# A change to a kernel

A Trainium2 kernel in raw Bass. Each change is traced through the code before it is run; then its result is given, and at the end why.

## The inputs

From the reference program:

~~~python
kernel_name = 'mk_flamingo_gated_d1_seqx_r8_3654a6'
~~~

The reference program's inputs, by name, type and shape:

~~~text
x: float32 [8, 128, 256]
ctx_2048: float32 [8, 128, 256]
g_xattn: float32 [1]
g_ffn: float32 [1]
L0_xattn_w: float32 [256]
L0_xattn_u: float32 [256]
L0_ffn_SU_ug: float32 [256]
L0_ffn_SU_dp: float32 [1024]
L0_ffn_Wscale_ug: float32 [2048]
L0_ffn_Wscale_dp: float32 [256]
L0_ffn_W_up: float32 [1024, 256]
L0_ffn_W_gate: float32 [1024, 256]
L0_ffn_W_down: float32 [256, 1024]
~~~

## The kernel

This version passes the check below. Parts that the changes do not touch are left out, as marked.

~~~python
from contextlib import ExitStack
import concourse.bass as bass
from concourse import mybir
F32 = mybir.dt.float32
F32R = mybir.dt.float32r
ALU = mybir.AluOpType
ACT = mybir.ActivationFunctionType
P = 128
NB = 8
C = 256
INTER = 1024
CT = C // P
JT = INTER // P
GB = 2
NG = NB // GB
GT = GB * P
GROUPS = ((0,), (1,), (2,), (3,))
LAST = len(GROUPS) - 1
SLOTS = len(GROUPS) * JT
EPS = 1e-5
C_MAX, C_MIN = 56.0, -50.0
M_NEG, M_POS = 0.45, 0.05
SCALE_DP = INTER ** -0.5
V_W, V_U, V_SUG, V_SDP, V_SUP, V_SGATE, V_WDP, V_GATE = 0, 2, 4, 6, 14, 22, 30, 32
NV = 34
WARM = GT
NBANKS = 4
LAG = 6
WHOLE = (0, 1)
HELD = (0, 1)
RING = 4
NM = JT // 2
PE_STAGES = {
    -1: [("warm", 9), ("keys", 0), ("warm", 2), ("w", 0), ("center", 0), ("warm", 2), ("w_rest", 0), ("x_part", 0), ("w", 1), ("w", 2), ("keys", 1),
        ("w_rest", 1), ("w", 3), ("warm", 2), ("y_part", 0), ("w_rest", 2), ("ones", 0), ("w_rest", 3), ("keys", 2)],
    1: [("keys", 3)],
    2: [("m", 0), ("m", 1)],
    3: [("m", 2)],
    4: [("fwht", 1), ("m", 3)],
    5: [("ones", 1)],
    11: [("fwht", 2)],
    12: [("ones", 2)],
    19: [("fwht", 3)],
    21: [("ones", 3)],
}
ACT_STAGES = {
    -1: [("setup", 0), ("own", 0), ("decay", 0), ("keys", 0), ("ratio", 0), ("signs", 0), ("w_hi", 0), ("center", 0), ("recip", 0), ("w_lo", 0), ("w_hi", 1),
        ("w_hi", 2), ("w_lo", 1), ("w_hi", 4), ("keys", 1), ("w_hi", 3), ("w_hi", 5), ("square", 0), ("rstd2", 0), ("norm1", 2), ("f_hi", 0),
        ("w_lo", 2), ("keys", 2), ("w_lo", 3), ("recip", 1), ("keys", 3)],
    0: [("m_hi", 0)],
    1: [("m_hi", 1), ("w_hi", 6)],
    2: [("m_hi", 2), ("w_hi", 7)],
    4: [("square", 1), ("m_hi", 3)],
    5: [("exp_block", (("recip", 2), ("rstd2", 1))), ("f_hi", 1)],
    9: [("x_hi", 2)],
    11: [("square", 2)],
    12: [("exp_block", (("recip", 3), ("rstd2", 2))), ("f_hi", 2)],
    17: [("x_hi", 3)],
    19: [("square", 3)],
    20: [("exp_block", (("rstd2", 3),))],
    21: [("f_hi", 3)],
}
DVE_STAGES = {
    -1: [("stats1", 0), ("setup_rows", 0), ("norm1", 0), ("setup_shift", 0), ("stats1", 1), ("scan_a", 0), ("mix_den", 0),
        ("av", 0), ("scan_av", 0), ("mix_num", 0), ("estimate", 0), ("newton", 0), ("stats1", 2), ("stats1", 3),
        ("scan_a", 1), ("root", 0), ("f_scaled", 0), ("mix_den", 1), ("f_lo", 0), ("av", 1), ("scan_av", 1), ("mix_num", 1),
        ("outs", 0), ("estimate", 1), ("newton", 1), ("x1", 1)],
    0: [("m_lo", 0)],
    1: [("m_lo", 1), ("scan_a", 2)],
    2: [("mix_den", 2), ("m_lo", 2)],
    3: [("scan_av", 2)],
    4: [("m_lo", 3), ("mix_num", 2)],
    5: [("root", 1), ("f_scaled", 1), ("f_lo", 1), ("scan_a", 3), ("estimate", 2)],
    7: [("newton", 2), ("x1", 2)],
    8: [("mix_den", 3), ("scan_av", 3), ("mix_num", 3), ("x_lo", 2)],
    12: [("root", 2), ("f_scaled", 2), ("f_lo", 2)],
    15: [("estimate", 3)],
    16: [("newton", 3), ("x1", 3), ("x_lo", 3)],
    20: [("root", 3), ("f_scaled", 3)],
    21: [("f_lo", 3)],
}
POOL_STAGES = {
    -1: [("rstd1", 0), ("rstd1", 1), ("norm1", 1), ("fly", 0), ("error", 0), ("fly", 1), ("fly", 2), ("rstd1", 2), ("fly", 3), ("rstd1", 3),
        ("fly", 4), ("norm1", 3), ("fly", 6), ("fly", 5), ("fly", 7), ("error", 1), ("w_lo", 4), ("w_lo", 5)],
    1: [("av", 2), ("w_lo", 6)],
    2: [("w_lo", 7), ("av", 3)],
    4: [("x1_first", 0)],
    6: [("error", 2)],
    9: [("sum", 2)],
    11: [("error", 3)],
    18: [("sum", 3)],
}
def stages(table):
    return [item for q in range(-1, SLOTS) for item in table.get(q, [])]
def places(table, name):
    return [g for n, g in stages(table) if n == name]
def group(q):
    return q // JT
def width(q):
    return GT * len(GROUPS[group(q)])
FILLS = []
# ... lines 102 to 105 left out
INDEX = {item: n for n, item in enumerate(FILLS)}
HALVES = [item for item in FILLS if item[0] in ("gate", "up")]
FILLED = {item: n + 1 for n, item in enumerate(HALVES)}
W_HI, M_HI = (places(ACT_STAGES, n) for n in ("w_hi", "m_hi"))
W_FULL, W_REST = (places(PE_STAGES, n) for n in ("w", "w_rest"))
X_HI = places(ACT_STAGES, "x_hi")
M_FULL = places(PE_STAGES, "m")
SHARED = ("norm1", "av", "error", "w_lo", "m_lo", "fly", "x_lo")
ON_DVE = {n: places(DVE_STAGES, n) for n in SHARED}
ON_POOL = {n: places(POOL_STAGES, n) for n in SHARED}
ON_ACT = {n: places(ACT_STAGES, n) for n in SHARED}
def build(nc, x, xt, ct, rows, consts, weights, w_down, out):
    with ExitStack() as stack:
        def sb(name, shape, dt=F32):
            return stack.enter_context(nc.sbuf_tensor(name, shape, dt))
        def bank(name):
            return stack.enter_context(nc.psum_tensor(name, [P, 512], F32))
        def sem(name):
            return stack.enter_context(nc.semaphore(name))
        X = sb("X", [P, NB, C])
        XT = sb("XT", [P, NG, CT, GT])
        V = sb("V", [P, NG, CT, GB, P])
        VR = sb("VR", [1, C])
        HI = sb("HI", [P, 3 * P + NV])
        STEP = sb("STEP", [P, GT])
        STEPR = sb("STEPR", [P, GT], F32R)
        WPLUS = sb("WPLUS", [P, C], F32R)
        TG = sb("TG", [P, 2])
        DEC, SUMU, CUR, RATIO, MPOS, NEGM, OUTS = (sb(n, [P, CT]) for n in ("DEC", "SUMU", "CUR", "RATIO", "MPOS", "NEGM", "OUTS"))
        NHALF = sb("NHALF", [P, GB])
        EPSC = sb("EPSC", [P, 1])
        ONES = sb("ONES", [P, P])
        MEAN, OWN = (sb(n, [P, P], F32R) for n in ("MEAN", "OWN"))
        GG = sb("GG", [P, CT, CT, P], F32R)
        AT = sb("AT", [P, CT, CT, P], F32R)
        D0 = sb("D0", [P, CT, GB, P])
        ALPHA = sb("ALPHA", [P, JT])
        WN = sb("WN", [P, 2, JT, C])
        WTH = sb("WTH", [P, 2, JT, CT, P], F32R)
        WTL = sb("WTL", [P, 2, JT, CT, P], F32R)
        DN = sb("DN", [P, JT, C])
        NI = sb("NI", [P, P], F32R)
        DB = sb("DB", [P, JT, C])
        MH = sb("MH", [P, JT, C], F32R)
        ML = sb("ML", [P, JT, C], F32R)
        BS1 = sb("BS1", [P, NB, 6])
        MV1 = sb("MV1", [P, NB, 2])
        VE1, RS1, NM1, NMR = (sb(n, [P, NB]) for n in ("VE1", "RS1", "NM1", "NMR"))
        EA = sb("EA", [P, NG - len(HELD), CT, GB, P])
        SQ = sb("SQ", [P, CT * GT + 1])
        SP_ = sb("SP_", [P, CT * GT + 1])
        YT = sb("YT", [P, CT, GT])
        DEN, R0 = (sb(n, [P, 2, CT, GB, P]) for n in ("DEN", "R0"))
        XH = sb("XH", [P, CT, GT], F32R)
        XL = sb("XL", [P, CT, GT], F32R)
        FSQ = sb("FSQ", [P, CT, GT])
        FSUM = sb("FSUM", [P, GT])
        RR, RB = (sb(n, [P, GT]) for n in ("RR", "RB"))
        FN = sb("FN", [P, CT, GT])
        FH = sb("FH", [P, NG, CT, GT], F32R)
        FL = sb("FL", [P, NG, CT, GT], F32R)
        S = sb("S", [P, RING * GT])
        H = sb("H", [P, RING * GT])
        HH = sb("HH", [P, JT, 2 * GT], F32R)
        HL = sb("HL", [P, JT, 2 * GT], F32R)
        UG = [bank(f"UG{i}") for i in range(NBANKS)]
        OD = bank("OD")
        KZ = bank("KZ")
        FX = bank("FX")
        VB = bank("VB")
        HAD, NEG, IDENT, VT = HI[:, 0:P], HI[:, P:2 * P], HI[:, 2 * P:3 * P], HI[:, 3 * P:3 * P + NV]
# ... lines 177 to 179 left out
        const_in, row_in, down_in, stored = (sem(n) for n in ("const_in", "row_in", "down_in", "stored"))
        w_in = {(m, h): sem(f"w{m}{h}_in") for m in range(2) for h in range(2)}
        steps_set, plus_clear, pads, d_clear, half, eps_set, ones_set, own_set = (sem(n) for n in (
            "steps_set", "plus_clear", "pads", "d_clear", "half", "eps_set", "ones_set", "own_set"))
        tanh_gate, decay_low, c_ready, m_ready, ratio_ready, decay_set, alpha, outs = (sem(n) for n in (
            "tanh_gate", "decay_low", "c_ready", "m_ready", "ratio_ready", "decay_set", "alpha", "outs"))
        signs, wplus, steps_r, centers, at_ready = (sem(n) for n in (
            "signs", "wplus", "steps_r", "centers", "at_ready"))
        filled, m_full, m_hi, w_full, w_hi, w_left, ni_ready = (sem(n) for n in (
            "filled", "m_full", "m_hi", "w_full", "w_hi", "w_left", "ni_ready"))
        by_dve, by_pool, by_act = ({n: sem(f"{n}_{e}") for n in SHARED} for e in ("dve", "pool", "act"))
        stats1, mv1, ve1, nm1, rstd1, shifted, k_turned, a_ready = (sem(n) for n in (
            "stats1", "mv1", "ve1", "nm1", "rstd1", "shifted", "k_turned", "a_ready"))
        scanned_a, scanned_v, den_ready, av_ready, num_ready = (sem(n) for n in ("scanned_a", "scanned_v", "den_ready", "av_ready", "num_ready"))
        ln_ready, r0_ready, y0_ready, y_ready = (sem(n) for n in ("ln_ready", "r0_ready", "y0_ready", "y_ready"))
        x1_first, x1_ready, x_hi, f_full, squared, summed, v_full, log_ready, rr_ready = (sem(n) for n in (
            "x1_first", "x1_ready", "x_hi", "f_full", "squared", "summed", "v_full", "log_ready", "rr_ready"))
        e_ready, f_scaled, f_hi, f_lo = (sem(n) for n in ("e_ready", "f_scaled", "f_hi", "f_lo"))
        silu_ready, h_ready, h_hi, h_lo, down_full, out_ready = (sem(n) for n in (
            "silu_ready", "h_ready", "h_hi", "h_lo", "down_full", "out_ready"))
        def arrival(g):
            return min(g, 2)
        def total(g, t):
            if g == LAST:
                return (OD, KZ)[(g + t) % 2][:, 0:GT * len(GROUPS[g])]
            return (OD, KZ)[g % 2][:, t * GT:(t + 1) * GT]
        def fill(item):
            if item[0] == "m":
                return (KZ, VB)[M_FULL.index(item[1]) % 2]
            return UG[INDEX[item] % NBANKS]
        def ring(tile, q):
            n, places = width(q), RING * GT // width(q)
            return tile[:, q % places * n:(q % places + 1) * n]
        def before(q):
            return q - RING
        def gate_part(q):
            return fill(("up", q))[:, 0:GT] if width(q) == GT else fill(("gate", q))[:, :]
        def up_part(q):
            return fill(("up", q))[:, GT:2 * GT] if width(q) == GT else fill(("up", q))[:, :]
        def wait_bank_free(eng, item):
            if item[0] == "m":
                k = M_FULL.index(item[1])
                if k == 0:
                    eng.wait_ge(a_ready, NG)
                elif k == 1:
                    eng.wait_ge(e_ready, 3)
                else:
                    wait_shared(eng, "m_lo", M_FULL[k - 2])
                return
            n = INDEX[item] - NBANKS
            if n >= 0:
# ... lines 231 to 237 left out
        def wait_shared(eng, name, *items):
            for on, done in ((ON_DVE, by_dve), (ON_POOL, by_pool), (ON_ACT, by_act)):
                counts = [on[name].index(n) + 1 for n in items if n in on[name]]
                if counts:
                    eng.wait_ge(done[name], max(counts))
        def w_part(tile, n):
            m, j = n % 2, 2 * (n // 2)
            return tile[:, m, j:j + 2, :, :].rearrange("p j t q -> p (j t q)")
        def n_part(n):
            return WN[:, n % 2, 2 * (n // 2):2 * (n // 2) + 2, :].rearrange("p j c -> p (j c)")
        def m_part(tile, a):
            return tile[:, 2 * a:2 * a + 2, :].rearrange("p j c -> p (j c)")
        def exps(g):
            if g in HELD:
                return OD[:, :].rearrange("p (t b q) -> p t b q", t=CT, b=GB)
            return EA[:, g - len(HELD), :, :, :]
        def values(g):
            if g in HELD:
                return OD[:, :].rearrange("p (t b q) -> p t b q", t=CT, b=GB)
            return V[:, g, :, :, :]
        def states(tile):
            return tile[:, 0:CT * GT].rearrange("p (t b q) -> p t b q", t=CT, b=GB)
        def lanes(tile):
            return tile.rearrange("p t b q -> p (t b) q")
        def normalise(eng, g, done):
            eng.wait_ge(rstd1, g + 1)
            for b in range(GB):
                n = GB * g + b
                i = eng.tensor_scalar(X[:, n, :], X[:, n, :], MV1[:, n, 0:1], RS1[:, n:n + 1], ALU.subtract, ALU.mult)
            i.then_inc(done, 1)
        def multiply_values(eng, g, done):
            eng.wait_ge(ctx_in[arrival(g)], 16)
            if g in HELD:
                eng.wait_ge(den_ready, g + 1)
            else:
                eng.wait_ge(a_ready, g + 1)
            eng.tensor_tensor(lanes(values(g)), lanes(exps(g)), lanes(V[:, g, :, :, :]), ALU.mult).then_inc(done, 1)
        def reciprocal_error(eng, g, done):
            eng.wait_ge(r0_ready, g + 1)
            eng.tensor_tensor(lanes(DEN[:, g % 2, :, :, :]), lanes(DEN[:, g % 2, :, :, :]), lanes(R0[:, g % 2, :, :, :]), ALU.mult).then_inc(done, 1)
        def split_weight(eng, n, done):
            eng.wait_ge(w_hi, W_HI.index(n) + 1)
            src = fill(("w", n))[:, :] if n in W_FULL else n_part(n)
            eng.tensor_tensor(w_part(WTL, n), src, w_part(WTH, n).bitcast(F32), ALU.subtract).then_inc(done, 1)
        def split_x1(eng, g, done):
            eng.wait_ge(x_hi, X_HI.index(g) + 1)
            if X_HI.index(g):
                eng.wait_ge(f_full, g)
            eng.tensor_tensor(XL[:, :, :], XT[:, g, :, :], XH[:, :, :].bitcast(F32), ALU.subtract).then_inc(done, 1)
        def fly(eng, n, done):
            level, h, sign = n // 4, n // 2 % 2, n % 2
            half = slice(h * JT // 2, (h + 1) * JT // 2)
            if level:
                wait_shared(eng, "fly", 2 * h, 2 * h + 1)
                s, d = (a[:, half, :].rearrange("p (two r) c -> p two (r c)", two=2) for a in (DB, DN))
                eng.tensor_tensor(d[:, sign, :], s[:, 0, :], s[:, 1, :], ALU.subtract if sign else ALU.add).then_inc(done, 1)
            else:
                eng.wait_ge(down_in, 16)
                s, d = (a[:, half, :].rearrange("p (i two) c -> p i two c", two=2) for a in (DN, DB))
                eng.tensor_tensor(d[:, :, sign, :], s[:, :, 0, :], s[:, :, 1, :], ALU.subtract if sign else ALU.add).then_inc(done, 1)
        block = stack.enter_context(nc.Block())
        @block.sync
        def _(sp):
            def load_x(i):
                b = slice(GB * i, GB * (i + 1) if i < 2 else NB)
                sp.dma_start(X[:, b, :], x[:, b, :]).then_inc(x_in[i], 16)
            def load_xt(i):
                g = slice(i, i + 1 if i < 2 else NG)
                sp.dma_start(XT[:, g, :, :], xt[:, g, :, :]).then_inc(xt_in[i], 16)
            def load_ctx(i):
                g = slice(i, i + 1 if i < 2 else NG)
                sp.dma_start(V[:, g, :, :, :], ct[:, g, :, :, :]).then_inc(ctx_in[i], 16)
            def load_w(m, h):
                j = slice(h * JT // 2, (h + 1) * JT // 2)
                sp.dma_start(WN[:, m, j, :], weights[:, m, j, :]).then_inc(w_in[m, h], 16)
            load_x(0)
            sp.dma_start(VR[:, :], rows).then_inc(row_in, 16)
            sp.dma_start(HI[:, :], consts).then_inc(const_in, 16)
            load_x(1)
            load_ctx(0)
            load_w(0, 0)
            load_xt(0)
            sp.dma_start(DN[:, :, :], w_down).then_inc(down_in, 16)
            load_w(1, 0)
            load_x(2)
            load_w(0, 1)
            load_w(1, 1)
            load_ctx(1)
            load_xt(1)
            load_ctx(2)
            load_xt(2)
            for g in range(LAST):
                sp.wait_ge(out_ready, CT * (g + 1))
                sp.dma_start(out[:, g, :, :], XT[:, g, :, :]).then_inc(stored, 16)
            for t in range(CT):
                sp.wait_ge(out_ready, CT * LAST + t + 1)
                sp.dma_start(out[:, GROUPS[LAST][0]:NG, t, :], XT[:, GROUPS[LAST][0]:NG, t, :]).then_inc(stored, 16)
            sp.wait_ge(stored, 16 * (LAST + CT))
        @block.gpsimd
        def _(pool):
            pool.memset(ONES[:, :], 1.0 / C).then_inc(ones_set, 1)
            pool.memset(WPLUS[:, :].bitcast(F32), 0.0).then_inc(plus_clear, 1)
            pool.iota(STEP[:, :].rearrange("p (b q) -> p b q", b=GB), [[0, GB], [-1, P]], 0, 0, allow_small_or_imprecise_dtypes=True).then_inc(steps_set, 1)
            pool.wait_ge(steps_set, 1)
            pool.tensor_copy(STEPR[:, :], STEP[:, :]).then_inc(steps_r, 1)
            pool.memset(D0[:, :, :, :], 0.0).then_inc(d_clear, 1)
            pool.memset(NHALF[:, :], -0.5).then_inc(half, 1)
            pool.memset(MEAN[:, :].bitcast(F32), -1.0 / C).then_inc(ones_set, 1)
            pool.memset(SQ[:, 0:1], 0.0).then_inc(pads, 1)
            pool.memset(SP_[:, 0:1], 0.0).then_inc(pads, 1)
            pool.memset(EPSC[:, :], EPS * C).then_inc(eps_set, 1)
            def stage(name, g):
                if name == "rstd1":
                    pool.wait_ge(half, 1)
                    pool.wait_ge(ve1, g + 1)
                    pool.tensor_tensor(RS1[:, GB * g:GB * (g + 1)], VE1[:, GB * g:GB * (g + 1)], NHALF[:, :], ALU.pow).then_inc(rstd1, 1)
                elif name == "fly":
                    fly(pool, g, by_pool["fly"])
                elif name == "x1_first":
                    pool.wait_ge(f_full, 1)
                    pool.tensor_tensor(XT[:, 0, :, :], XT[:, 0, :, :], YT[:, :, :], ALU.add).then_inc(x1_first, 1)
                elif name == "norm1":
                    normalise(pool, g, by_pool["norm1"])
                elif name == "w_lo":
                    split_weight(pool, g, by_pool["w_lo"])
                elif name == "av":
                    multiply_values(pool, g, by_pool["av"])
                elif name == "error":
                    reciprocal_error(pool, g, by_pool["error"])
                elif name == "x_lo":
                    split_x1(pool, g, by_pool["x_lo"])
                elif name == "sum":
                    pool.wait_ge(squared, CT + g)
                    if g > 2:
                        pool.wait_ge(v_full, g)
                    pool.tensor_tensor(FSUM[:, :], FSQ[:, 0, :], FSQ[:, 1, :], ALU.add).then_inc(summed, 1)
            for q in range(-1, SLOTS):
                if q >= 0:
                    n = width(q)
                    pool.wait_ge(h_hi, q + 1)
                    pool.tensor_tensor(HL[:, q % JT, 0:n], ring(H, q), HH[:, q % JT, 0:n].bitcast(F32), ALU.subtract).then_inc(h_lo, 1)
                for name, g in POOL_STAGES.get(q, []):
                    stage(name, g)
        @block.scalar
        def _(act):
            def stage(name, g):
# ... lines 384 to 397 left out
                elif name == "own":
                    act.wait_ge(const_in, 16)
                    act.activation(OWN[:, :], IDENT, ACT.Copy, bias=-1.0 / C).then_inc(own_set, 1)
                    act.activation(NI[:, :], IDENT, ACT.Copy, scale=-1.0).then_inc(ni_ready, 1)
                elif name == "signs":
                    act.wait_ge(const_in, 16)
                    for o in range(CT):
                        for t in range(CT):
                            act.activation(GG[:, o, t, :], NEG if o and t else HAD, ACT.Copy, scale=VT[:, V_SUG + t:V_SUG + t + 1]).then_inc(signs, 1)
                elif name == "center":
                    act.wait_ge(centers, 1)
                    act.activation(AT[:, :, :, :].rearrange("p o t q -> p t o q"), FX[:, :].rearrange("p (t o q) -> p t o q", t=CT, o=CT),
                                   ACT.Copy).then_inc(at_ready, 1)
                elif name == "norm1":
                    act.wait_ge(rstd1, g + 1)
                    act.wait_ge(nm1, g - 1)
                    for n in range(GB * g, GB * (g + 1)):
                        act.activation(NMR[:, n:n + 1], NM1[:, n:n + 1], ACT.Copy, scale=RS1[:, n:n + 1]).then_inc(shifted, 1)
                    for b in range(GB):
                        n = GB * g + b
                        act.wait_ge(shifted, GB * (g - 2) + b + 1)
                        i = act.activation(X[:, n, :], X[:, n, :], ACT.Identity, scale=RS1[:, n:n + 1], bias=NMR[:, n:n + 1])
                    i.then_inc(by_act["norm1"], 1)
                elif name == "keys":
                    act.wait_ge(k_turned, g + 1)
# ... lines 423 to 426 left out
                    for t in range(CT):
                        i = act.activation(exps(g)[:, t, :, :], KZ[:, t * GT:(t + 1) * GT].rearrange("p (b q) -> p b q", b=GB),
                                           ACT.Exp, bias=NEGM[:, t:t + 1])
                    i.then_inc(a_ready, 1)
                elif name == "recip":
                    act.wait_ge(den_ready, g + 1)
# ... lines 433 to 474 left out
                elif name == "rstd2":
                    act.wait_ge(v_full, g + 1)
                    if g == 0:
                        act.wait_ge(eps_set, 1)
                    act.activation(RR[:, :], VB[:, 0:GT], ACT.Ln, bias=EPSC[:, 0:1]).then_inc(log_ready, 1)
                    act.wait_ge(log_ready, g + 1)
                    if g:
                        act.wait_ge(e_ready, 3 * g)
                    act.activation(RR[:, :], RR[:, :], ACT.Exp, scale=-0.5).then_inc(rr_ready, 1)
                elif name == "f_hi":
                    for t in range(CT):
                        act.wait_ge(f_scaled, CT * g + t + 1)
                        act.activation(FH[:, g, t, :], FN[:, t, :], ACT.Copy).then_inc(f_hi, 1)
            def hi(q):
                n = width(q)
                act.wait_ge(h_ready, q + 1)
                act.activation(HH[:, q % JT, 0:n], ring(H, q), ACT.Copy).then_inc(h_hi, 1)
            def gate(q):
                j = q % JT
                if q == 0:
                    act.preload_act_table_set("silu_and_others")
                if before(q) >= 0:
                    act.wait_ge(h_ready, before(q) + 1)
                act.wait_ge(filled, FILLED["up" if width(q) == GT else "gate", q])
                act.activation(ring(S, q), gate_part(q), ACT.Silu, scale=VT[:, V_SGATE + j:V_SGATE + j + 1]).then_inc(silu_ready, 1)
                if q:
                    hi(q - 1)
# ... lines 502 to 508 left out
        def _(dve):
            def setup_rows():
                dve.wait_ge(row_in, 16)
                dve.wait_ge(plus_clear, 1)
                dve.tensor_scalar(WPLUS[0:1, :], VR[:, :], 0.0, None, ALU.max).then_inc(wplus, 1)
                dve.wait_ge(wplus, 1)
                dve.scalar_tensor_tensor(out=WPLUS[32:33, :], in0=VR[:, :], scalar=0.0, in1=WPLUS[0:1, :].bitcast(F32),
                                         op0=ALU.max, op1=ALU.subtract).then_inc(wplus, 1)
                dve.wait_ge(const_in, 16)
                dve.tensor_scalar(DEC[:, :], VT[:, V_W:V_W + CT], 0.0, None, ALU.min).then_inc(decay_low, 1)
            def setup_shift():
                dve.wait_ge(const_in, 16)
                dve.scalar_tensor_tensor(out=SUMU[:, :], in0=VT[:, V_W:V_W + CT], scalar=0.0, in1=VT[:, V_U:V_U + CT],
                                         op0=ALU.max, op1=ALU.add).then_inc(c_ready, 1)
                dve.wait_ge(c_ready, 1)
                dve.tensor_scalar(CUR[:, :], SUMU[:, :], C_MAX, C_MIN, ALU.min, ALU.max).then_inc(c_ready, 1)
                dve.wait_ge(c_ready, 2)
                dve.tensor_scalar(MPOS[:, :], CUR[:, :], 0.0, -M_POS, ALU.max, ALU.mult).then_inc(m_ready, 1)
                dve.wait_ge(m_ready, 1)
                dve.scalar_tensor_tensor(out=NEGM[:, :], in0=CUR[:, :], scalar=-M_NEG, in1=MPOS[:, :], op0=ALU.mult, op1=ALU.add).then_inc(m_ready, 1)
            def scan(tile, g, steps, done):
                dve.tensor_tensor_scan(tile[:, 1:CT * GT + 1], D0[:, :, :, :].rearrange("p t b q -> p (t b q)"), steps,
                                       0.0, ALU.mult, ALU.add).then_inc(done, 1)
                dve.wait_ge(done, 2 * g + 1)
                dve.memset(tile[:, P:CT * GT:P], 0.0).then_inc(done, 1)
            def stage(name, g):
# ... lines 535 to 538 left out
                elif name == "outs":
                    dve.wait_ge(const_in, 16)
                    dve.scalar_tensor_tensor(out=ALPHA[:, :], in0=VT[:, V_SUP:V_SUP + JT], scalar=SCALE_DP, in1=VT[:, V_SDP:V_SDP + JT],
                                             op0=ALU.mult, op1=ALU.mult).then_inc(alpha, 1)
                    dve.wait_ge(const_in, 16)
                    dve.wait_ge(tanh_gate, 2)
                    dve.tensor_scalar(OUTS[:, :], VT[:, V_WDP:V_WDP + CT], TG[:, 1:2], None, ALU.mult).then_inc(outs, 1)
                elif name == "stats1":
                    dve.wait_ge(x_in[arrival(g)], 16)
                    part = slice(GB * g, GB * (g + 1))
                    for n in range(GB * g, GB * (g + 1)):
                        dve.bn_stats(BS1[:, n, :], X[:, n, :]).then_inc(stats1, 1)
                    dve.wait_ge(stats1, (g + 1) * GB)
                    for n in range(GB * g, GB * (g + 1)):
                        i = dve.bn_aggr(MV1[:, n, :], BS1[:, n, :])
                    i.then_inc(mv1, 1)
                    dve.wait_ge(mv1, g + 1)
                    dve.tensor_scalar(VE1[:, part], MV1[:, part, 1], EPS, None, ALU.add).then_inc(ve1, 1)
                    if g in ON_ACT["norm1"]:
                        dve.tensor_scalar(NM1[:, part], MV1[:, part, 0], -1.0, None, ALU.mult).then_inc(nm1, 1)
                elif name == "norm1":
                    normalise(dve, g, by_dve["norm1"])
                elif name == "av":
                    multiply_values(dve, g, by_dve["av"])
                elif name == "scan_a":
                    dve.wait_ge(decay_set, CT)
                    dve.wait_ge(pads, 2)
                    if g:
                        dve.wait_ge(den_ready, g)
                    dve.wait_ge(a_ready, g + 1)
                    scan(SQ, g, OD[:, :] if g in HELD else EA[:, g - len(HELD), :, :, :].rearrange("p t b q -> p (t b q)"), scanned_a)
                elif name == "scan_av":
# ... lines 571 to 608 left out
                elif name == "x1":
# ... lines 610 to 612 left out
                    xg = XT[:, g, :, :].rearrange("p t (b q) -> p (t b) q", q=P)
                    dve.scalar_tensor_tensor(out=xg, in0=lanes(values(g)), scalar=TG[:, 0:1], in1=xg, op0=ALU.mult, op1=ALU.add).then_inc(x1_ready, 1)
                elif name == "x_lo":
                    split_x1(dve, g, by_dve["x_lo"])
                elif name == "root":
                    var = VB[:, 0:GT]
                    dve.wait_ge(rr_ready, g + 1)
                    dve.scalar_tensor_tensor(out=var, in0=var, scalar=EPS * C, in1=RR[:, :], op0=ALU.add, op1=ALU.mult).then_inc(e_ready, 1)
                    dve.wait_ge(e_ready, 3 * g + 1)
                    dve.tensor_tensor(var, var, RR[:, :], ALU.mult).then_inc(e_ready, 1)
                    dve.wait_ge(e_ready, 3 * g + 2)
                    dve.scalar_tensor_tensor(out=RB[:, :], in0=var, scalar=3.0, in1=RR[:, :], op0=ALU.subtract, op1=ALU.mult).then_inc(e_ready, 1)
                elif name == "f_scaled":
                    dve.wait_ge(e_ready, 3 * g + 3)
                    if g:
                        dve.wait_ge(f_hi, CT * g)
                        dve.wait_ge(f_lo, g)
                    for t in range(CT):
                        dve.scalar_tensor_tensor(out=FN[:, t, :], in0=FX[:, t * GT:(t + 1) * GT], scalar=-0.5, in1=RB[:, :],
                                                 op0=ALU.mult, op1=ALU.mult).then_inc(f_scaled, 1)
                elif name == "f_lo":
                    dve.wait_ge(f_hi, CT * (g + 1))
                    dve.tensor_tensor(FL[:, g, :, :], FN[:, :, :], FH[:, g, :, :].bitcast(F32), ALU.subtract).then_inc(f_lo, 1)
                elif name == "fly":
                    fly(dve, g, by_dve["fly"])
                elif name == "w_lo":
                    split_weight(dve, g, by_dve["w_lo"])
                elif name == "m_lo":
                    dve.wait_ge(m_hi, M_HI.index(g) + 1)
                    dve.tensor_tensor(m_part(ML, g), fill(("m", g))[:, :], m_part(MH, g).bitcast(F32), ALU.subtract).then_inc(by_dve["m_lo"], 1)
            def out_of(g, t):
                xg = XT[:, GROUPS[g][0]:GROUPS[g][-1] + 1, t, :]
                dve.wait_ge(down_full, g + 1 if g < LAST else LAST + 1 + t)
                if g == 0:
                    dve.wait_ge(x1_first, 1)
                dve.scalar_tensor_tensor(out=xg, in0=total(g, t).rearrange("p (g n) -> p g n", n=GT), scalar=OUTS[:, t:t + 1], in1=xg,
                                         op0=ALU.mult, op1=ALU.add).then_inc(out_ready, 1)
            def hidden(q):
                j, n = q % JT, width(q)
                dve.wait_ge(silu_ready, q + 1)
                if n > GT:
                    dve.wait_ge(filled, FILLED["up", q])
                if q == 0:
                    dve.wait_ge(alpha, 1)
                    dve.wait_ge(outs, 1)
                if before(q) >= 0:
                    dve.wait_ge(h_lo, before(q) + 1)
                dve.scalar_tensor_tensor(out=ring(H, q), in0=ring(S, q), scalar=ALPHA[:, j:j + 1], in1=up_part(q),
                                         op0=ALU.mult, op1=ALU.mult).then_inc(h_ready, 1)
            for q in range(-1, SLOTS):
                if q >= 0:
# ... lines 664 to 671 left out
        @block.tensor
        def _(pe):
            def stage(name, g):
                if name == "warm":
                    pe.wait_ge(ones_set, 1)
                    for _ in range(g):
                        pe.matmul(VB[:, 0:WARM].rearrange("p (k q) -> p k q", q=P), ONES[:, :], ONES[:, :].unsqueeze(1).broadcast_to([P, WARM // P, P]),
                                  start=True, stop=True)
                elif name == "keys":
                    if g == 0:
                        pe.wait_ge(const_in, 16)
                    else:
                        pe.wait_ge(a_ready, g)
                    wait_shared(pe, "norm1", g)
                    for t in range(CT):
                        for b in range(GB):
                            pe.matmul(KZ[:, t * GT + b * P:t * GT + (b + 1) * P], X[:, GB * g + b, t * P:(t + 1) * P], IDENT, is_transpose=True,
# ... lines 689 to 695 left out
                elif name == "center":
                    pe.wait_ge(signs, CT * CT)
                    pe.wait_ge(own_set, 1)
                    pe.wait_ge(ones_set, 2)
# ... lines 700 to 726 left out
                elif name == "w":
                    item, m, j = ("w", g), g % 2, 2 * (g // 2)
                    wait_bank_free(pe, item)
                    pe.wait_ge(const_in, 16)
                    pe.wait_ge(w_in[m, j // NM], 16)
# ... lines 732 to 735 left out
                elif name == "w_rest":
                    pe.wait_ge(w_hi, W_HI.index(g) + 1)
                    pe.wait_ge(ni_ready, 1)
                    pe.matmul(fill(("w", g))[:, :], NI[:, :], w_part(WTH, g), start=False, stop=True, skip_group_check=True).then_inc(w_left, 1)
                elif name == "fwht":
                    pe.wait_ge(f_scaled, CT * g)
                    if g in WHOLE:
                        pe.wait_ge(x1_ready, g)
                        for t in range(CT):
                            for o in range(CT):
                                i = pe.matmul(FX[:, o * GT:(o + 1) * GT], AT[:, o, t, :].bitcast(F32), XT[:, g, t, :],
                                              start=(o == t == 0), stop=(t == CT - 1), skip_group_check=True)
                    else:
                        pe.wait_ge(x_hi, X_HI.index(g) + 1)
                        for n, part in enumerate((XH, XL)):
                            if n:
                                wait_shared(pe, "x_lo", g)
                            for o in range(CT):
                                for t in range(CT):
# ... lines 755 to 757 left out
                elif name == "ones":
                    if g == 1:
                        pe.wait_ge(squared, CT + 1)
                        wait_shared(pe, "m_lo", *M_FULL[1::2])
                        for t in range(CT):
                            i = pe.matmul(VB[:, 0:GT], ONES[:, :], FSQ[:, t, :], start=(t == 0), stop=(t == CT - 1))
                    elif g:
                        pe.wait_ge(e_ready, 3 * g)
                        pe.wait_ge(summed, g - 1)
                        i = pe.matmul(VB[:, 0:GT], ONES[:, :], FSUM[:, :], start=True, stop=True)
# ... lines 768 to 784 left out
                def product(m, w, f, t, start, stop):
                    dst = gate_part(q) if m == 0 else up_part(q)
                    return pe.matmul(dst.rearrange("p (g n) -> p g n", n=GT), w[:, m, j, t, :], f[:, chunks, t, :],
                                     start=start, stop=stop, skip_group_check=True)
# ... lines 789 to 817 left out
            def down_part(q, t):
                g, j = divmod(q, JT)
                n = width(q)
                for k, (m, h) in enumerate(((MH, HH), (ML, HH), (MH, HL))):
                    a = pe.matmul(total(g, t), m[:, j, t * P:(t + 1) * P], h[:, j, 0:n],
                                  start=(j == 0 and k == 0 and (t == 0 or g == LAST)), stop=(j == JT - 1 and k == 2), skip_group_check=True)
                if j == JT - 1 and (t == CT - 1 or g == LAST):
                    a.then_inc(down_full, 1)
            def down(q):
                g, j = divmod(q, JT)
                pe.wait_ge(h_lo, q + 1)
                if q < JT and j % 2 == 0:
                    wait_shared(pe, "m_lo", j // 2)
                for t in range(CT):
                    if j == 0 and (t == 0 or g == LAST):
                        user = g - 2 + t
                        if user >= 0:
                            pe.wait_ge(out_ready, CT * (user + 1))
                        elif user == -1:
                            wait_shared(pe, "m_lo", *M_FULL[0::2])
                        else:
                            pe.wait_ge(x1_ready, len(HELD) - 1)
                    down_part(q, t)
            for q in range(-1, SLOTS):
                if q >= 0:
                    up(q)
                if q >= LAG:
                    down(q - LAG)
                for name, g in PE_STAGES.get(q, []):
                    stage(name, g)
            for q in range(SLOTS - LAG, SLOTS):
                pe.wait_ge(h_lo, q + 1)
                down_part(q, 0)
            for q in range(SLOTS - LAG, SLOTS):
                down_part(q, 1)
def hadamard(n):
    import numpy as np
    h = np.ones((1, 1), np.float32)
    while h.shape[0] < n:
        h = np.block([[h, h], [h, -h]])
    return h
def kernel(**inputs):
# ... lines 860 to 862 left out
    def turned(a):
        return np.ascontiguousarray(np.asarray(a).reshape(NG, GB, P, CT, P).transpose(4, 0, 3, 1, 2).reshape(P, NG, CT, GT))
# ... lines 865 to 881 left out
    args = [nc.dram_tensor(n, a.shape, F32, kind="ExternalInput").ap() for n, a in arrays.items()]
    out = nc.dram_tensor("out_0", (P, NG, CT, GT), F32, kind="ExternalOutput").ap()
# ... lines 884 to 887 left out
~~~

## The check

Each version is built for the chip and then run in the instruction-level simulator with its race detector on. The run must end, and the outputs must be finite and agree with the reference within bounds. A version can fail by a data race, a semaphore race, a deadlock, NaN or inf, wrong values, a read of memory that it has not written, or a refusal by the build. The simulator fills memory that was never written with NaN and refuses most reads of bytes that still belong to an earlier tile. The race detector takes semaphore waits and drains, with what follows from them, as order. Queue order serves between TensorE's matmuls and transposes, except in the row-tile case below; on another engine it does not order a compute instruction's write after an earlier compute instruction's read, whatever the distance. It also counts as data races, when nothing orders them, two engines on one PSUM bank and 32-partition quadrant, reads included; two matmuls from different row tiles of one tiling mode into one bank and quadrant; and two Pool instructions in which different Q7 cores both read or both write the same 16 partitions, the cores being counted from each operand's start partition. A wait on an engine's compute instruction covers its earlier compute instructions. Most reads of SBUF or PSUM bytes last written under another tensor's name are refused, padding included.

## Change 1, to the kernel above

~~~diff
--- before.py
+++ after.py
@@ -26,72 +26,72 @@
 WARM = GT
 NBANKS = 4
 LAG = 6
+TAIL = 3
 WHOLE = (0, 1)
 HELD = (0, 1)
 RING = 4
 NM = JT // 2
 PE_STAGES = {
-    -1: [("warm", 9), ("keys", 0), ("warm", 2), ("w", 0), ("center", 0), ("warm", 2), ("w_rest", 0), ("x_part", 0), ("w", 1), ("w", 2), ("keys", 1),
-        ("w_rest", 1), ("w", 3), ("warm", 2), ("y_part", 0), ("w_rest", 2), ("ones", 0), ("w_rest", 3), ("keys", 2)],
-    1: [("keys", 3)],
-    2: [("m", 0), ("m", 1)],
-    3: [("m", 2)],
-    4: [("fwht", 1), ("m", 3)],
-    5: [("ones", 1)],
-    11: [("fwht", 2)],
+    -1: [("warm", 9), ("keys", 0), ("warm", 5), ("center", 0), ("w", 0), ("warm", 2), ("x_part", 0), ("w_rest", 0), ("w", 1), ("w", 2),
+        ("w_rest", 1), ("w", 3), ("y_part", 0), ("keys", 1), ("w_rest", 2), ("ones", 0), ("w_rest", 3), ("warm_kz", 9)],
+    0: [("keys", 2)],
+    1: [("m", 0)],
+    2: [("m", 1)],
+    3: [("fwht", 1), ("m", 2)],
+    4: [("keys", 3), ("m", 3), ("ones", 1)],
+    9: [("fwht", 2)],
     12: [("ones", 2)],
-    19: [("fwht", 3)],
-    21: [("ones", 3)],
+    16: [("fwht", 3)],
+    18: [("ones", 3)],
 }
 ACT_STAGES = {
-    -1: [("setup", 0), ("own", 0), ("decay", 0), ("keys", 0), ("ratio", 0), ("signs", 0), ("w_hi", 0), ("center", 0), ("recip", 0), ("w_lo", 0), ("w_hi", 1),
-        ("w_hi", 2), ("w_lo", 1), ("w_hi", 4), ("keys", 1), ("w_hi", 3), ("w_hi", 5), ("square", 0), ("rstd2", 0), ("norm1", 2), ("f_hi", 0),
-        ("w_lo", 2), ("keys", 2), ("w_lo", 3), ("recip", 1), ("keys", 3)],
-    0: [("m_hi", 0)],
-    1: [("m_hi", 1), ("w_hi", 6)],
-    2: [("m_hi", 2), ("w_hi", 7)],
-    4: [("square", 1), ("m_hi", 3)],
-    5: [("exp_block", (("recip", 2), ("rstd2", 1))), ("f_hi", 1)],
-    9: [("x_hi", 2)],
-    11: [("square", 2)],
-    12: [("exp_block", (("recip", 3), ("rstd2", 2))), ("f_hi", 2)],
-    17: [("x_hi", 3)],
-    19: [("square", 3)],
-    20: [("exp_block", (("rstd2", 3),))],
-    21: [("f_hi", 3)],
+    -1: [("setup", 0), ("own", 0), ("decay", 0), ("keys", 0), ("ratio", 0), ("signs", 0), ("center", 0), ("recip", 0), ("w_hi", 0), ("w_lo", 0), ("w_hi", 1),
+        ("w_hi", 2), ("w_lo", 1), ("w_hi", 3), ("w_hi", 4), ("ve1", 2), ("square", 0), ("ve1", 3), ("keys", 1), ("rstd2", 0), ("norm1", 2), ("f_hi", 0),
+        ("w_lo", 2), ("recip", 1), ("w_lo", 3), ("w_hi", 5), ("keys", 2)],
+    1: [("m_hi", 0), ("w_hi", 6)],
+    2: [("m_hi", 1), ("w_hi", 7)],
+    3: [("square", 1), ("m_hi", 2)],
+    4: [("exp_block", (("recip", 2), ("m_hi", 3), ("rstd2", 1), ("keys", 3))), ("f_hi", 1)],
+    6: [("x_hi", 2)],
+    9: [("square", 2)],
+    12: [("exp_block", (("rstd2", 2), ("recip", 3))), ("f_hi", 2)],
+    14: [("x_hi", 3)],
+    16: [("square", 3)],
+    18: [("exp_block", (("rstd2", 3),)), ("f_hi", 3)],
 }
 DVE_STAGES = {
-    -1: [("stats1", 0), ("setup_rows", 0), ("norm1", 0), ("setup_shift", 0), ("stats1", 1), ("scan_a", 0), ("mix_den", 0),
+    -1: [("stats1", 0), ("setup_rows", 0), ("norm1", 0), ("setup_shift", 0), ("stats1", 1), ("outs", 0), ("scan_a", 0), ("mix_den", 0),
         ("av", 0), ("scan_av", 0), ("mix_num", 0), ("estimate", 0), ("newton", 0), ("stats1", 2), ("stats1", 3),
         ("scan_a", 1), ("root", 0), ("f_scaled", 0), ("mix_den", 1), ("f_lo", 0), ("av", 1), ("scan_av", 1), ("mix_num", 1),
-        ("outs", 0), ("estimate", 1), ("newton", 1), ("x1", 1)],
-    0: [("m_lo", 0)],
-    1: [("m_lo", 1), ("scan_a", 2)],
-    2: [("mix_den", 2), ("m_lo", 2)],
-    3: [("scan_av", 2)],
-    4: [("m_lo", 3), ("mix_num", 2)],
-    5: [("root", 1), ("f_scaled", 1), ("f_lo", 1), ("scan_a", 3), ("estimate", 2)],
-    7: [("newton", 2), ("x1", 2)],
-    8: [("mix_den", 3), ("scan_av", 3), ("mix_num", 3), ("x_lo", 2)],
-    12: [("root", 2), ("f_scaled", 2), ("f_lo", 2)],
-    15: [("estimate", 3)],
-    16: [("newton", 3), ("x1", 3), ("x_lo", 3)],
-    20: [("root", 3), ("f_scaled", 3)],
-    21: [("f_lo", 3)],
+        ("estimate", 1), ("newton", 1), ("x1", 1)],
+    0: [("scan_a", 2), ("mix_den", 2)],
+    1: [("m_lo", 0)],
+    2: [("m_lo", 1)],
+    3: [("scan_av", 2), ("m_lo", 2), ("mix_num", 2)],
+    4: [("m_lo", 3), ("root", 1), ("f_scaled", 1), ("f_lo", 1), ("estimate", 2), ("newton", 2)],
+    5: [("x1", 2)],
+    6: [("scan_a", 3), ("x_lo", 2)],
+    8: [("mix_den", 3), ("scan_av", 3)],
+    9: [("mix_num", 3)],
+    12: [("root", 2), ("f_scaled", 2), ("f_lo", 2), ("estimate", 3)],
+    13: [("newton", 3), ("x1", 3)],
+    14: [("x_lo", 3)],
+    18: [("root", 3), ("f_scaled", 3), ("f_lo", 3)],
 }
 POOL_STAGES = {
-    -1: [("rstd1", 0), ("rstd1", 1), ("norm1", 1), ("fly", 0), ("error", 0), ("fly", 1), ("fly", 2), ("rstd1", 2), ("fly", 3), ("rstd1", 3),
-        ("fly", 4), ("norm1", 3), ("fly", 6), ("fly", 5), ("fly", 7), ("error", 1), ("w_lo", 4), ("w_lo", 5)],
-    1: [("av", 2), ("w_lo", 6)],
-    2: [("w_lo", 7), ("av", 3)],
-    4: [("x1_first", 0)],
-    6: [("error", 2)],
+    -1: [("rstd1", 0), ("rstd1", 1), ("fly", 0), ("fly", 1), ("error", 0), ("norm1", 1), ("fly", 2), ("rstd1", 2), ("fly", 3), ("rstd1", 3),
+        ("fly", 4), ("fly", 6), ("fly", 5), ("fly", 7), ("w_lo", 4), ("error", 1), ("w_lo", 5), ("av", 2), ("norm1", 3)],
+    1: [("w_lo", 6)],
+    2: [("w_lo", 7)],
+    3: [("error", 2)],
+    5: [("av", 3)],
+    6: [("x1_first", 0)],
     9: [("sum", 2)],
     11: [("error", 3)],
-    18: [("sum", 3)],
+    16: [("sum", 3)],
 }
 def stages(table):
-    return [item for q in range(-1, SLOTS) for item in table.get(q, [])]
+    return [part for q in range(-1, SLOTS) for item in table.get(q, []) for part in (item[1] if item[0] == "exp_block" else (item,))]
 def places(table, name):
     return [g for n, g in stages(table) if n == name]
 def group(q):
@@ -201,11 +201,11 @@
             return min(g, 2)
         def total(g, t):
             if g == LAST:
-                return (OD, KZ)[(g + t) % 2][:, 0:GT * len(GROUPS[g])]
+                return (FX, VB)[t][:, 0:GT * len(GROUPS[g])]
             return (OD, KZ)[g % 2][:, t * GT:(t + 1) * GT]
         def fill(item):
             if item[0] == "m":
-                return (KZ, VB)[M_FULL.index(item[1]) % 2]
+                return (KZ, VB, OD, OD)[M_FULL.index(item[1])]
             return UG[INDEX[item] % NBANKS]
         def ring(tile, q):
             n, places = width(q), RING * GT // width(q)
@@ -220,11 +220,13 @@
             if item[0] == "m":
                 k = M_FULL.index(item[1])
                 if k == 0:
-                    eng.wait_ge(a_ready, NG)
+                    eng.wait_ge(a_ready, 3)
                 elif k == 1:
                     eng.wait_ge(e_ready, 3)
+                elif k == 2:
+                    eng.wait_ge(x1_ready, 1)
                 else:
-                    wait_shared(eng, "m_lo", M_FULL[k - 2])
+                    wait_shared(eng, "m_lo", M_FULL[2])
                 return
             n = INDEX[item] - NBANKS
             if n >= 0:
@@ -315,9 +317,9 @@
             sp.dma_start(HI[:, :], consts).then_inc(const_in, 16)
             load_x(1)
             load_ctx(0)
+            sp.dma_start(DN[:, :, :], w_down).then_inc(down_in, 16)
             load_w(0, 0)
             load_xt(0)
-            sp.dma_start(DN[:, :, :], w_down).then_inc(down_in, 16)
             load_w(1, 0)
             load_x(2)
             load_w(0, 1)
@@ -408,14 +410,20 @@
                     act.wait_ge(centers, 1)
                     act.activation(AT[:, :, :, :].rearrange("p o t q -> p t o q"), FX[:, :].rearrange("p (t o q) -> p t o q", t=CT, o=CT),
                                    ACT.Copy).then_inc(at_ready, 1)
+                elif name == "ve1":
+                    act.wait_ge(mv1, g + 1)
+                    part = slice(GB * g, GB * (g + 1))
+                    act.activation(VE1[:, part], MV1[:, part, 1], ACT.Copy, bias=EPS).then_inc(ve1, 1)
+                    if g in ON_ACT["norm1"]:
+                        act.activation(NM1[:, part], MV1[:, part, 0], ACT.Copy, scale=-1.0).then_inc(nm1, 1)
                 elif name == "norm1":
                     act.wait_ge(rstd1, g + 1)
-                    act.wait_ge(nm1, g - 1)
+                    act.wait_ge(nm1, ON_ACT["norm1"].index(g) + 1)
                     for n in range(GB * g, GB * (g + 1)):
                         act.activation(NMR[:, n:n + 1], NM1[:, n:n + 1], ACT.Copy, scale=RS1[:, n:n + 1]).then_inc(shifted, 1)
                     for b in range(GB):
                         n = GB * g + b
-                        act.wait_ge(shifted, GB * (g - 2) + b + 1)
+                        act.wait_ge(shifted, GB * ON_ACT["norm1"].index(g) + b + 1)
                         i = act.activation(X[:, n, :], X[:, n, :], ACT.Identity, scale=RS1[:, n:n + 1], bias=NMR[:, n:n + 1])
                     i.then_inc(by_act["norm1"], 1)
                 elif name == "keys":
@@ -552,10 +560,9 @@
                     for n in range(GB * g, GB * (g + 1)):
                         i = dve.bn_aggr(MV1[:, n, :], BS1[:, n, :])
                     i.then_inc(mv1, 1)
-                    dve.wait_ge(mv1, g + 1)
-                    dve.tensor_scalar(VE1[:, part], MV1[:, part, 1], EPS, None, ALU.add).then_inc(ve1, 1)
-                    if g in ON_ACT["norm1"]:
-                        dve.tensor_scalar(NM1[:, part], MV1[:, part, 0], -1.0, None, ALU.mult).then_inc(nm1, 1)
+                    if g < 2:
+                        dve.wait_ge(mv1, g + 1)
+                        dve.tensor_scalar(VE1[:, part], MV1[:, part, 1], EPS, None, ALU.add).then_inc(ve1, 1)
                 elif name == "norm1":
                     normalise(dve, g, by_dve["norm1"])
                 elif name == "av":
@@ -672,16 +679,20 @@
         @block.tensor
         def _(pe):
             def stage(name, g):
-                if name == "warm":
+                if name in ("warm", "warm_kz"):
                     pe.wait_ge(ones_set, 1)
+                    if name == "warm_kz":
+                        pe.wait_ge(a_ready, len(HELD))
                     for _ in range(g):
-                        pe.matmul(VB[:, 0:WARM].rearrange("p (k q) -> p k q", q=P), ONES[:, :], ONES[:, :].unsqueeze(1).broadcast_to([P, WARM // P, P]),
+                        pe.matmul((VB if name == "warm" else KZ)[:, 0:WARM].rearrange("p (k q) -> p k q", q=P), ONES[:, :], ONES[:, :].unsqueeze(1).broadcast_to([P, WARM // P, P]),
                                   start=True, stop=True)
                 elif name == "keys":
                     if g == 0:
                         pe.wait_ge(const_in, 16)
                     else:
                         pe.wait_ge(a_ready, g)
+                    if g == 3:
+                        wait_shared(pe, "m_lo", M_FULL[0])
                     wait_shared(pe, "norm1", g)
                     for t in range(CT):
                         for b in range(GB):
@@ -758,7 +769,7 @@
                 elif name == "ones":
                     if g == 1:
                         pe.wait_ge(squared, CT + 1)
-                        wait_shared(pe, "m_lo", *M_FULL[1::2])
+                        wait_shared(pe, "m_lo", M_FULL[1])
                         for t in range(CT):
                             i = pe.matmul(VB[:, 0:GT], ONES[:, :], FSQ[:, t, :], start=(t == 0), stop=(t == CT - 1))
                     elif g:
@@ -830,13 +841,18 @@
                     wait_shared(pe, "m_lo", j // 2)
                 for t in range(CT):
                     if j == 0 and (t == 0 or g == LAST):
-                        user = g - 2 + t
-                        if user >= 0:
+                        user = g - 2
+                        if g == LAST:
+                            if t == 0:
+                                pe.wait_ge(f_scaled, CT * NG)
+                            else:
+                                pe.wait_ge(e_ready, 3 * NG)
+                        elif user >= 0:
                             pe.wait_ge(out_ready, CT * (user + 1))
                         elif user == -1:
-                            wait_shared(pe, "m_lo", *M_FULL[0::2])
+                            pe.wait_ge(a_ready, NG)
                         else:
-                            pe.wait_ge(x1_ready, len(HELD) - 1)
+                            wait_shared(pe, "m_lo", *M_FULL[2:])
                     down_part(q, t)
             for q in range(-1, SLOTS):
                 if q >= 0:
@@ -845,10 +861,14 @@
                     down(q - LAG)
                 for name, g in PE_STAGES.get(q, []):
                     stage(name, g)
-            for q in range(SLOTS - LAG, SLOTS):
+            for q in range(SLOTS - LAG, SLOTS - 1):
                 pe.wait_ge(h_lo, q + 1)
                 down_part(q, 0)
-            for q in range(SLOTS - LAG, SLOTS):
+            for q in range(SLOTS - LAG, SLOTS - LAG + TAIL):
+                down_part(q, 1)
+            pe.wait_ge(h_lo, SLOTS)
+            down_part(SLOTS - 1, 0)
+            for q in range(SLOTS - LAG + TAIL, SLOTS):
                 down_part(q, 1)
 def hadamard(n):
     import numpy as np
~~~

### Trace

1. Hunks in order.
 - Tables: `TAIL = 3`; stages move on all five engines; `warm_kz` and ACT `ve1` are new; `keys 3` and `m_hi 3` enter an `exp_block`; `stages` flattens such blocks.
 - `total`: the last group moves from OD/KZ to FX/VB.
 - `fill`/`wait_bank_free`: m parts use KZ, VB, OD, OD with new waits.
 - Sync: the `w_down` DMA is issued earlier.
 - ACT: `ve1` writes VE1 and NM1; the norm1 counts use an index.
 - DVE: `stats1` keeps VE1 only for g < 2 and loses NM1.
 - PE: `warm_kz` into KZ; `keys 3` waits for m_lo; `ones 1` waits for one m_lo; the first waits of `down` change; the tail is reordered.

2. Does flattening keep the counts right? `M_HI` = [0,1,2,3] only because `("m_hi", 3)` inside the block is now listed. `m_lo 3` waits `m_hi` >= 4, and ACT issues four in that order. `W_HI` is now [0..7], so `w_lo 4` waits 5 and `w_lo 5` waits 6. `X_HI` stays [2,3] and `ON_ACT["norm1"]` is [2]. The dispatch of `exp_block` is left out; the counts agree.

3. VE1 now has two writers: DVE increments `ve1` for groups 0 and 1, ACT for 2 and 3. Could ACT's increment meet the wait >= 2? ACT first runs `act.wait_ge(mv1, g + 1)` with 3. That increment comes from a DVE instruction after both DVE `ve1` instructions, and such a wait covers them. ACT therefore brings 2 to 3 and then 4. Pool waits 1, 2, 3, 4 in order. The semaphore is monotone with ordered increments.

4. The removed `mv1` wait and NM1 write. ACT writes NM1[4:6] with `nm1` to 1; norm1 2 waits `ON_ACT["norm1"].index(2) + 1` = 1. The `shifted` waits are 1 and 2, as many as the two NMR instructions give. Group 3 on Pool reads MV1 after `rstd1` >= 4, which follows ACT's `ve1` 4 and hence `mv1` 4. A Copy with an immediate bias on [P,2] of SBUF is an ordinary ScalarE operation: the Trainium skill's ScalarE page gives `func(scale * in + bias)` with immediates.

5. KZ, in order: keys 0, keys 1, nine `warm_kz`, keys 2, m 0, keys 3, totals of group 1. `warm_kz` waits `a_ready` >= 2, so both exponentials have read KZ. keys 2 also needs 2 and follows on PE. m 0 waits `a_ready` 3; keys 3 waits `m_lo` 1, and that m_lo itself waited for m_hi 0. Group 1 at q = 14 has user = -1 and waits `a_ready` 4. Every reader on another engine is covered.

6. VB: warm, ones 0, m 1, ones 1 to 3, last totals. m 1 waits `e_ready` 3, the end of root 0's reads. ones 1 waits `m_lo` count 2. ones 2 and 3 wait 6 and 9. The last group's t = 1 waits `e_ready` 12, root 3's third instruction, which follows rr_ready 4 and so ACT's Ln read. The bank is then free.

7. OD: does m 2 at q = 3 overwrite held values? `x1_ready` >= 1 comes from x1 1, the first x1 in the DVE table and the last use of `values(1)`; scans and products of groups 0 and 1 are earlier on DVE. m 3 waits m_lo 2, i.e. count 3. down(0) has user = -2 and waits `M_FULL[2:]`, count 4. Group 2 has user 0 and waits `out_ready` 2. Nothing is overwritten early.

8. FX: the last group's t = 0 waits `f_scaled` 8, after the final FX reads. Square 3's ACT reads precede rstd2 3 on ACT, whose rr_ready root 3 awaits. With OD out of use for group 3, `start` is true at j = 0 for both t, one bank each, so neither first matmul clears the other's bits, as the Trainium skill's PSUM page requires.

9. The tail: SLOTS = 32, LAG = 6. The loop ends with down(25). Then t = 0 for 26..30 with h_lo 27..31, t = 1 for 26..28, h_lo 32, (31,0), t = 1 for 29..31. Each slot appears once per t. `down_full` rises to 4 at (31,0) and 5 at (31,1), matching `LAST + 1 + t`.

10. Deadlock at the prologue. DVE newton 0 needs error 0 on Pool, which needs recip 0 on ACT, which needs mix_den 0 and keys 0. PE center precedes w 0, and ACT center precedes w_hi 0, so neither blocks. ACT ve1 2 needs stats1 2, after newton 0, which needs nothing later from ACT. PE keys 1 follows y_part 0, and Pool norm1 1 follows error 0. rstd2 0 on ACT needs ones 0, preceded by w_rest 2 and w_hi 2, already issued. ACT keys 2 needs PE keys 2 after up(0), which needs f_hi 0 and f_lo 0 and the freed banks; ACT w_lo 0..3 come before keys 2. Pool av 2 then gets `a_ready` 3. No cycle shows.

11. Deadlock at q = 3 and 4. Pool error 2 waits for recip 2, first in ACT's block at q = 4; Pool has already given HL(3). PE keys 3 needs norm1 3, m_lo 0; m 3 needs m_lo 2 from DVE q = 3; ones 1 follows. ACT m_hi 3, rstd2 1, keys 3 follow that order, then f_hi 1. DVE m_lo 3, root 1, f_scaled 1, f_lo 1, newton 2 wait only on these and on earlier work.

12. Later trips. Pool error 3 at q = 11 waits for recip 3 at ACT q = 12, behind rstd2 2, which needs ones 2 at PE q = 12 after down(6), h_lo 7; Pool has passed h_lo 12. hidden(12) needs h_lo 9. x_lo 3 waits f_full 3 from fwht 2 at q = 9. Sum 3, ones 3 and rstd2 3 line up at 16 and 18; f_hi 3 precedes slot 24. The chain advances.

13. Shared buffers. mix_den 2 rewrites DEN[0] after scan_a 2; whether its left-out lines wait on that scan is not visible, though scan_a 2 itself contains a DVE self-wait, `dve.wait_ge(done, 2 * g + 1)`, covering newton 0 and 1. That wait orders the older reads. `x1_first` at Pool q = 6 precedes out_of(0), which waits for it; f_full 1 guards its XT write. The earlier `w_down` DMA keeps its own semaphore.

14. No fault was found. The riskiest new access is m 2 into OD at q = 3, closed by `eng.wait_ge(x1_ready, 1)`; next comes the two-engine `ve1`, closed by the `mv1` wait. What remains is in the left-out waits of keys, recip and mix_den. A pass is forecast.

Verdict before the run: it passes the check (chance of passing: 77 in 100).

### Result

The version passed the check. It also gave the right result on a Trainium2 chip.

## Why change 1 passed

A near version failed with a data race:

~~~text
PsumBankConflict: PSUM bank conflict (core 0): Activation READ(VB) and the earlier PE WRITE(VB) both use PSUM bank 7, partitions 0-31, and nothing orders them: the earlier instruction is PE instruction #71 and engine Activation is only synchronized with PE instructions through #61.
Prior Instruction I-984 :  PE Matmult out=[dt.float32@VB_set:[[512, 128], [1, 256]]] in=[dt.float32@ONES_set:[[128, 128], [0, 2], [1, 128]], dt.float32@ONES_set:[[128, 128], [1, 128]]] start_tensor_calc=True stop_tensor_calc=True tile_size=(128, 128) tile_position=(0, 0) 
[cut]
~~~

From that version to this one (the hunks that bear on the fault; 8 others are left out):

~~~diff
--- before.py
+++ after.py
@@ -34,15 +34,14 @@
 PE_STAGES = {
     -1: [("warm", 9), ("keys", 0), ("warm", 5), ("center", 0), ("w", 0), ("warm", 2), ("x_part", 0), ("w_rest", 0), ("w", 1), ("w", 2),
-        ("w_rest", 1), ("w", 3), ("y_part", 0), ("keys", 1), ("w_rest", 2), ("ones", 0), ("w_rest", 3), ("warm", 10)],
+        ("w_rest", 1), ("w", 3), ("y_part", 0), ("keys", 1), ("w_rest", 2), ("ones", 0), ("w_rest", 3), ("warm_kz", 9)],
     0: [("keys", 2)],
     1: [("m", 0)],
     2: [("m", 1)],
     3: [("fwht", 1), ("m", 2)],
-    4: [("keys", 3), ("ones", 1)],
-    5: [("m", 3)],
-    11: [("fwht", 2)],
+    4: [("keys", 3), ("m", 3), ("ones", 1)],
+    9: [("fwht", 2)],
     12: [("ones", 2)],
-    19: [("fwht", 3)],
-    21: [("ones", 3)],
+    16: [("fwht", 3)],
+    18: [("ones", 3)],
 }
 ACT_STAGES = {
@@ -683,8 +680,10 @@
         def _(pe):
             def stage(name, g):
-                if name == "warm":
+                if name in ("warm", "warm_kz"):
                     pe.wait_ge(ones_set, 1)
+                    if name == "warm_kz":
+                        pe.wait_ge(a_ready, len(HELD))
                     for _ in range(g):
-                        pe.matmul(VB[:, 0:WARM].rearrange("p (k q) -> p k q", q=P), ONES[:, :], ONES[:, :].unsqueeze(1).broadcast_to([P, WARM // P, P]),
+                        pe.matmul((VB if name == "warm" else KZ)[:, 0:WARM].rearrange("p (k q) -> p k q", q=P), ONES[:, :], ONES[:, :].unsqueeze(1).broadcast_to([P, WARM // P, P]),
                                   start=True, stop=True)
                 elif name == "keys":
~~~

The tight place is the warm-up run that ends the PE prologue. In the near version `("warm", 10)` comes after `("ones", 0)` and `("w_rest", 3)`, and every warm matmul writes `VB[:, 0:WARM]` after only `ones_set`. VB then holds the sum of squares that `rstd2` 0 reads with `act.activation(RR[:, :], VB[:, 0:GT], ACT.Ln, ...)`. That read waits for `v_full`, which cannot cover PE instructions issued later. The message shows this pair: an Activation READ(VB), and PE #71 writing VB from ONES with a `[0, 2]` broadcast, while Activation is synchronized only through #61. The broadcast matches the warm loop, so #71 is likely one of the ten. Where the warm matmuls ran first they would also replace the sum before it is read.

This version sends the run to KZ as `("warm_kz", 9)` and adds `pe.wait_ge(a_ready, len(HELD))`, that is 2. `a_ready` rises after the exponentials of each `keys` stage, so ACT has finished reading groups 0 and 1 from KZ. The next KZ writer, `keys` 2, is also on PE, and `m` 1, the next PE writer of VB, waits `e_ready` 3, the end of `root` 0, which itself reads and writes VB on DVE. The rule, from the check's text and the message, is that two engines on one bank and quadrant must be ordered.

The trace in hindsight. The forecast was right. Step 5 decided it: `warm_kz` waits `a_ready` >= 2, and `keys` 2 follows on PE. Step 6 rightly places the warm matmuls before `ones` 0 in VB, though step 14 ranks `m` 2 into OD as riskier. Step 1 is false at "stages move on all five engines": there are four stage tables, for PE, ACT, DVE and Pool. The slot counts, `f_scaled` 8, `e_ready` 12 and `down_full` 4 and 5 recount correctly. Steps 2, 10 and 13 leaned on left-out lines of `exp_block`, `recip` and `mix_den`; the pass shows no race or deadlock there in the simulator. The correct chip result is a separate observation.

To carry over. When filler matmuls are moved behind a real result on PE, check that the bank they write has no reader on another engine still to come that waits only on an earlier PE instruction, since such a wait does not cover them.
